# A change to a kernel

A Trainium2 kernel in Tile for eight cores. Each change is traced through the code before it is run; then its result is given, and at the end why.

## The inputs

From the reference program:

~~~python
kernel_name = 'mk_recurrent_d2_jaxref_r8_0ba7a1'
~~~

The reference program's inputs, by name, type and shape, before any split over the cores:

~~~text
L0_attn_x: bfloat16 [4, 256, 512]
L0_attn_wq: bfloat16 [512, 512]
L0_attn_wk: bfloat16 [512, 512]
L0_attn_wv: bfloat16 [512, 512]
L0_attn_wo: bfloat16 [512, 512]
L0_ffn_gate_w: bfloat16 [8, 512]
L0_ffn_gate_b: bfloat16 [8]
L0_ffn_expert_w: bfloat16 [8, 512, 512]
L0_ffn_expert_b: bfloat16 [8, 512]
L1_attn_w_qkv: bfloat16 [768, 512]
L1_attn_b_qkv: bfloat16 [768]
L1_attn_w_dense: bfloat16 [512, 512]
L1_attn_b_dense: bfloat16 [512]
L1_ffn_router_w: bfloat16 [4, 512]
L1_ffn_A: bfloat16 [4, 16, 512]
L1_ffn_B: bfloat16 [4, 512, 16]
~~~

## The kernel

This version passes the check below.

~~~python
import numpy as np
import ml_dtypes
import concourse.bass as bass
from concourse import mybir
from concourse.libnrt import (
    PhysicalAddress,
    get_dma_mask_from_physical,
    logical_to_physical_core_id,
)
F32 = mybir.dt.float32
BF = mybir.dt.bfloat16
H = mybir.dt.float16
U32 = mybir.dt.uint32
ALU = mybir.AluOpType
ACTF = mybir.ActivationFunctionType
AX = mybir.AxisListType
NEG = -1.0e30
EPS = 1e-5
def input_shard_spec():
    return {
        "L0_attn_x": (("core_a", "core_b"), None, None),
        "L0_attn_wq": ("hbm", None),
        "L0_attn_wk": ("hbm", None),
        "L0_attn_wv": ("hbm", None),
        "L1_attn_w_qkv": ("hbm", None),
        "L1_attn_b_qkv": ("hbm",),
    }
def _tables():
    p = np.arange(128)
    th = np.arange(256).astype(np.float32)
    inv = (1.0 / np.float32(1e6) ** (np.arange(0, 16, 2, dtype=np.float32) / np.float32(16))).astype(np.float32)
    fr = (th[:, None] * inv[None, :]).astype(np.float32)
    emb = np.concatenate([fr, fr], -1)
    c1, s1 = np.cos(emb), np.sin(emb)
    s1 = np.concatenate([-s1[:, :8], s1[:, 8:]], -1)
    c0, s0 = np.cos(th), np.sin(th)
    tab = np.zeros((128, 80), np.float32)
    for b in range(2):
        r = p + 128 * b
        tab[:, 3 * b], tab[:, 3 * b + 1], tab[:, 3 * b + 2] = c0[r], s0[r], -s0[r]
        tab[:, 16 + 16 * b : 32 + 16 * b] = c1[r]
        tab[:, 48 + 16 * b : 64 + 16 * b] = s1[r]
    cst = np.zeros((128, 520), np.float32)
    cst[:, 0:128] = np.eye(128)
    cst[:, 256:384] = np.where(p[None, :] > p[:, None], NEG, 0)
    cst[:, 384:512] = np.where(p[:, None] > p[None, :], NEG, 0)
    cst[:, 512:520] = np.arange(8)[None, :]
    return tab, cst.astype(ml_dtypes.bfloat16)
def _pair_target(arm):
    me = arm.logical
    rank = me % 8
    dst = me - rank + (rank ^ 1)
    ps, pd = _phys(arm, me), _phys(arm, dst)
    return PhysicalAddress.from_phys(pd), get_dma_mask_from_physical(ps, pd)
def _phys(arm, logical):
    return logical_to_physical_core_id(logical, arm.node_id_4, trn_type="TRN2")
def _to_zero(arm, rank):
    me = arm.logical - arm.logical % 8 + rank
    ps, pd = _phys(arm, me), _phys(arm, arm.logical - arm.logical % 8)
    return PhysicalAddress.from_phys(pd), get_dma_mask_from_physical(ps, pd)
def kernel(tc, ins, outs):
    nc = tc.nc
    v, s, g, te, sy = nc.vector, nc.scalar, nc.gpsimd, nc.tensor, nc.sync
    tab_np, cst_np = _tables()
    tab_d = nc.inline_tensor(tab_np, name="tab_d")
    cst_d = nc.inline_tensor(cst_np, name="cst_d")
    idh_d = nc.inline_tensor(np.eye(128, dtype=np.float16), name="idh_d")
    x = ins["L0_attn_x"]
    out = outs[0]
    groups = [list(range(8))]
    ENG = mybir.EngineType
    with (
        tc.sbuf_pool(name="one", bufs=1) as one,
        tc.sbuf_pool(name="wk", bufs=2) as wk,
        tc.psum_pool(name="psA", bufs=7) as psA,
        tc.psum_pool(name="psB", bufs=1) as psB,
    ):
        xt = [one.tile([128, 512], BF, name=f"x{b}") for b in range(2)]
        sy.dma_start(out=xt[0][:], in_=x[0, 0:128, :])
        s.dma_start(out=xt[1][:], in_=x[0, 128:256, :])
        half = s.partition_id() % 2
        xo_ = one.tile([128, 512], BF, name="xown")
        s.dma_start(out=xo_[:], in_=x[0, bass.ds(half * 128, 128), :])
        cst = one.tile([128, 520], BF, name="cst")
        idh = one.tile([128, 128], H, name="idh")
        sy.dma_start(out=idh[:], in_=idh_d[:, :])
        warm = one.tile([128, 1], F32, name="warm")
        g.memset(warm[:], 0.0)
        s.activation(warm[:], warm[:], ACTF.Tanh)
        tab = one.tile([128, 80], F32, name="tab")
        s.dma_start(out=tab[:], in_=tab_d[:, :])
        s.dma_start(out=cst[:], in_=cst_d[:, :])
        def wT(name, src, rows):
            t = one.tile([128, 4, rows], BF, name=name)
            sy.dma_start_transpose(out=t[:], in_=src)
            return t
        def wN(name, src):
            n = src.shape[0] // 128
            t = one.tile([128, n, 512], BF, name=name)
            sy.dma_start(out=t[:], in_=src.rearrange("(o p) c -> p o c", p=128))
            return t
        gw = one.tile([12, 512], BF, name="gw")
        gb = one.tile([128, 8], BF, name="gb")
        eb = one.tile([8, 512], BF, name="eb")
        bq = one.tile([1, 384], BF, name="bq")
        bd = one.tile([1, 512], BF, name="bd")
        bn = one.tile([128, 4, 4, 16], BF, name="bn")
        s.dma_start(out=gw[0:8, :], in_=ins["L0_ffn_gate_w"][:, :])
        s.dma_start(out=gw[8:12, :], in_=ins["L1_ffn_router_w"][:, :])
        s.dma_start(out=gb[:], in_=ins["L0_ffn_gate_b"][:].unsqueeze(0).to_broadcast([128, 8]))
        wkT = wT("wkT", ins["L0_attn_wk"][:, :], 256)
        wqT = wT("wqT", ins["L0_attn_wq"][:, :], 256)
        wvT = wT("wvT", ins["L0_attn_wv"][:, :], 256)
        ewT = []
        for e in range(8):
            ewT.append(wT(f"ewT{e}", ins["L0_ffn_expert_w"][e, :, :], 512))
            if e == 0:
                sy.dma_start(out=eb[:], in_=ins["L0_ffn_expert_b"][:, :])
        woT = wT("woT", ins["L0_attn_wo"][:, :], 512)
        wqkvT = wT("wqkvT", ins["L1_attn_w_qkv"][:, :], 384)
        aT = wT("aT", ins["L1_ffn_A"][:, :, :].flatten_outer_dims(), 64)
        sy.dma_start(out=bq[:], in_=ins["L1_attn_b_qkv"][:].unsqueeze(0))
        wdn = wN("wdn", ins["L1_attn_w_dense"][:, :])
        sy.dma_start(out=bd[:], in_=ins["L1_attn_b_dense"][:].unsqueeze(0))
        for e in range(4):
            sy.dma_start(out=bn[:, :, e, :], in_=ins["L1_ffn_B"][e, :, :].rearrange("(o p) r -> p o r", p=128))
        idb = cst[:, 0:128]
        triS2, triS, triT = cst[:, 128:384], cst[:, 256:384], cst[:, 384:512]
        ms = tc.manual_schedule(engines={ENG.PE, ENG.DVE, ENG.Activation, ENG.Pool})
        ms.__enter__()
        onesb = one.tile([128, 128], BF, name="onesb")
        g.memset(onesb[:], 1.0)
        kpads, qpads = [], []
        for i, val in enumerate((-4.0, -16.0)):
            kp = one.tile([128, 2, 16, 32], H, name=f"kp{i}")
            qp = one.tile([128, 2, 16, 32], H, name=f"qp{i}")
            kpads.append(kp)
            qpads.append(qp)
        ev = [one.tile([128, 7, 256], BF, name=f"ev{i}") for i in range(2)]
        def pads(i):
            g.memset(kpads[i][:], 0.0)
            g.memset(kpads[i][:, :, :, 16:17], (-4.0, -16.0)[i])
            g.memset(qpads[i][:], 0.0)
        pads(0)
        mhalf = one.tile([128, 1], F32, name="mhalf")
        v.memset(mhalf[:], -0.5)
        def rstd(mv, name):
            rs = one.tile([128, 1], F32, name="rs" + name)
            ve = wk.tile([128, 1], F32, name="ve")
            v.tensor_scalar(ve[:], mv[:, 1:2], EPS, None, op0=ALU.add)
            g.tensor_tensor(rs[:], ve[:], mhalf[:], op=ALU.pow)
            return rs
        def layernorm(src, name):
            st = wk.tile([128, 6], F32, name="st")
            mv = one.tile([128, 2], F32, name="mv" + name)
            v.bn_stats(st[:], src)
            v.bn_aggr(mv[:], st[:])
            return mv, rstd(mv, name)
        def normed(src, mv, rs, name):
            xn = one.tile([128, 512], H, name="xn" + name)
            v.tensor_scalar(xn[:], src, mv[:, 0:1], rs[:], op0=ALU.subtract, op1=ALU.mult)
            return xn
        def transpose4(dst, src, copy):
            ps = psA.tile([128, 4, 128], H, name="psa")
            for c in range(4):
                te.transpose(ps[:, c, :], src[:, c * 128 : (c + 1) * 128], idh[:])
            copy(dst, ps[:])
        def vcopy(d, a):
            v.tensor_copy(d, a)
        def scopy(d, a):
            s.activation(d, a, ACTF.Copy)
        xnT = one.tile([128, 4, 2, 128], H, name="xnT")
        mv_a, rs_a = layernorm(xt[0][:], "00")
        st1 = wk.tile([128, 6], F32, name="st")
        v.bn_stats(st1[:], xt[1][:])
        xn_a = normed(xt[0][:], mv_a, rs_a, "00")
        mv_b = one.tile([128, 2], F32, name="mv01")
        v.bn_aggr(mv_b[:], st1[:])
        rs_b = rstd(mv_b, "01")
        transpose4(xnT[:, :, 0, :], xn_a[:], vcopy)
        xn_b = normed(xt[1][:], mv_b, rs_b, "01")
        transpose4(xnT[:, :, 1, :], xn_b[:], vcopy)
        va0 = one.tile([128, 2, 16, 17], H, name="va0")
        g.memset(va0[:, :, :, 16:17], 1.0)
        va1 = one.tile([128, 2, 4, 17], H, name="va1")
        g.memset(va1[:, :, :, 16:17], 1.0)
        iota8 = one.tile([128, 8], F32, name="iota8")
        g.tensor_copy(iota8[:], cst[:, 512:520])
        for t in ev:
            g.memset(t[:], 0.0)
        def proj(w, b):
            ps = psA.tile([128, 256], F32, name="psa")
            for c in range(4):
                te.matmul(ps[:], lhsT=xnT[:, c, b, :], rhs=w[:, c, :], start=c == 0, stop=c == 3)
            return ps
        def rope0(ps, b, pad, between):
            pv = ps[:].rearrange("p (h n t) -> p h n t", n=8, t=2)
            a = wk.tile([128, 16, 8, 2], F32, name="ra")
            s.activation(a[:], pv, ACTF.Copy, scale=tab[:, 3 * b : 3 * b + 1])
            o = pad[:, b, :, 0:16].rearrange("p h (n t) -> p h n t", t=2)
            v.scalar_tensor_tensor(o[:, :, :, 0], pv[:, :, :, 1], tab[:, 3 * b + 2 : 3 * b + 3], a[:, :, :, 0], op0=ALU.mult, op1=ALU.add)
            between()
            v.scalar_tensor_tensor(o[:, :, :, 1], pv[:, :, :, 0], tab[:, 3 * b + 1 : 3 * b + 2], a[:, :, :, 1], op0=ALU.mult, op1=ALU.add)
            between()
        def turn(dst, pad, b, scale, copy):
            ps = psA.tile([128, 4, 128], H, name="psa")
            for c in range(4):
                te.transpose(ps[:, c, :], pad[:, b, 4 * c : 4 * c + 4, :].rearrange("p h r -> p (h r)"), idh[:])
            if copy is s:
                s.activation(dst[:, :, b, :], ps[:], ACTF.Copy, scale=scale)
            else:
                v.tensor_scalar(dst[:, :, b, :], ps[:], scale, None, op0=ALU.mult)
        gT = one.tile([128, 4, 12], BF, name="gT")
        xTo = one.tile([128, 4, 128], BF, name="xTo")
        def top(lg):
            m8 = wk.tile([128, 8], F32, name="m8")
            i8 = wk.tile([128, 8], U32, name="i8")
            f8 = wk.tile([128, 8], F32, name="f8")
            v.max(m8[:], lg)
            yield
            v.max_index(i8[:], m8[:], lg)
            yield
            v.tensor_copy(f8[:], i8[:])
            yield
            tops.append((m8, f8))
        tops = []
        oh = one.tile([128, 8], BF, name="oh")
        psls = []
        def gate_steps():
            st = wk.tile([128, 6], F32, name="st")
            mv0 = one.tile([128, 2], F32, name="mvown")
            v.bn_stats(st[:], xo_[:])
            yield
            v.bn_aggr(mv0[:], st[:])
            yield
            rs0 = rstd(mv0, "own")
            yield
            psl = psls[0]
            t8 = wk.tile([128, 8], F32, name="t8")
            v.tensor_scalar(t8[:], psl[:, 1, :], mv0[:, 0:1], None, op0=ALU.mult)
            yield
            lg = wk.tile([128, 8], F32, name="lg")
            v.tensor_tensor(lg[:], psl[:, 0, :], t8[:], op=ALU.subtract)
            yield
            v.scalar_tensor_tensor(lg[:], lg[:], rs0[:], gb[:], op0=ALU.mult, op1=ALU.add)
            yield
            yield from top(lg[:])
            v.tensor_scalar(oh[:], iota8[:], tops[0][1][:, 0:1], None, op0=ALU.is_equal)
            yield
        gate = gate_steps()
        def gstep():
            next(gate, 0)
        def nop():
            pass
        kT0 = one.tile([128, 4, 2, 128], H, name="kT0")
        qT0 = one.tile([128, 4, 2, 128], H, name="qT0")
        pk0 = proj(wkT, 0)
        rope0(pk0, 0, kpads[0], nop)
        pq0 = proj(wqT, 0)
        rope0(pq0, 0, qpads[0], nop)
        psg = psB.tile([128, 4, 12], BF, name="psb")
        for c in range(4):
            te.transpose(psg[:, c, :], gw[:, c * 128 : (c + 1) * 128], cst[0:12, 0:12])
        scopy(gT[:], psg[:])
        turn(kT0, kpads[0], 0, 1.0, s)
        pk1 = proj(wkT, 1)
        psx = psB.tile([128, 4, 128], BF, name="psb")
        for c in range(4):
            te.transpose(psx[:, c, :], xo_[:, c * 128 : (c + 1) * 128], idb)
        turn(qT0, qpads[0], 0, 0.25, v)
        rope0(pk1, 1, kpads[0], nop)
        scopy(xTo[:], psx[:])
        pq1 = proj(wqT, 1)
        for _ in range(3):
            gstep()
        psl = psB.tile([128, 2, 8], F32, name="psb")
        psls.append(psl)
        for c in range(4):
            te.matmul(psl[:, 1, :], lhsT=onesb[:], rhs=gT[:, c, 0:8], start=c == 0, stop=c == 3)
        for c in range(4):
            te.matmul(psl[:, 0, :], lhsT=xTo[:, c, :], rhs=gT[:, c, 0:8], start=c == 0, stop=c == 3, skip_group_check=True)
        rope0(pq1, 1, qpads[0], gstep)
        def vproj():
            ps = psB.tile([128, 2, 256], F32, name="psb")
            for b in range(2):
                for c in range(4):
                    te.matmul(ps[:, b, :], lhsT=xnT[:, c, b, :], rhs=wvT[:, c, :], start=c == 0, stop=c == 3, skip_group_check=True)
            scopy(va0[:, :, :, 0:16], ps[:].rearrange("p b (h d) -> p b h d", d=16))
        rows = [slice(32 * i, 32 * i + 32) for i in range(4)]
        class attention:
            def __init__(self, name, kT, qT, qpad, scale, va_of):
                self.kT, self.qT, self.qpad, self.scale, self.va = kT, qT, qpad, scale, va_of
                self.ctx = one.tile([128, 2, 256], H, name="ctx" + name)
                self.ctxT = one.tile([128, 2, 2, 128], H, name="ctxT" + name)
                self.qTm = one.tile([128, 4, 2, 128], H, name="qTm" + name)
                self.p0, self.p1 = [None] * 4, {}
            def quad(self, n=4):
                return [psA.tile([128, 2, 2, 128], F32, name="psa") for _ in range(n)]
            def mask(self, ps, tri, part):
                for gg in range(len(ps)):
                    d = ps[gg][:].rearrange("p a b k -> p (a b) k") if part is None else ps[gg][:, :, part, :]
                    te.matmul(d, lhsT=idb, rhs=tri.unsqueeze(1).to_broadcast([128, d.shape[1], 128]), start=True, stop=False, skip_group_check=True)
            def pre(self):
                self.ps0 = self.quad()
                self.mask(self.ps0, triS, None)
            def s_b0(self, f, mid):
                ps = self.ps0
                for c in range(4):
                    for gg in range(4):
                        te.matmul(ps[gg][:, c // 2, c % 2, :], lhsT=self.qT[rows[gg], c, 0, :], rhs=self.kT[rows[gg], c, 0, :], start=False, stop=True, skip_group_check=True)
                mid()
                qp = self.qpad[:, 0, :, 16].rearrange("p (c g) -> p c g", g=4)
                for gg in range(4):
                    v.tensor_reduce(qp[:, :, gg], ps[gg][:].rearrange("p a b k -> p (a b) k"), axis=AX.X, op=ALU.max)
                    f(0)
            def s_b1(self, x):
                ps = self.quad()
                self.mask(ps, triS, 1)
                for cc in range(2):
                    for gg in range(4):
                        te.matmul(ps[gg][:, cc, :, :], lhsT=self.qT[rows[gg], 2 * x + cc, 1, :], rhs=self.kT[rows[gg], 2 * x + cc, :, :], start=False, stop=True, skip_group_check=True)
                qp = self.qpad[:, 1, 8 * x : 8 * x + 8, 16].rearrange("p (c g) -> p c g", g=4)
                for gg in range(4):
                    v.tensor_reduce(qp[:, :, gg], ps[gg][:].rearrange("p c b k -> p c (b k)"), axis=AX.X, op=ALU.max)
            def m_t(self, b, c0, c1):
                pm = psB.tile([128, c1 - c0, 128], H, name="psb")
                for c in range(c0, c1):
                    te.transpose(pm[:, c - c0, :], self.qpad[:, b, 4 * c : 4 * c + 4, :].rearrange("p h r -> p (h r)"), idh[:])
                s.activation(self.qTm[:, c0:c1, b, :], pm[:], ACTF.Copy, scale=self.scale)
            def t_b0(self):
                ps = self.quad()
                self.mask(ps, triT, None)
                for c in range(4):
                    for gg in range(4):
                        te.matmul(ps[gg][:, c // 2, c % 2, :], lhsT=self.kT[rows[gg], c, 0, :], rhs=self.qTm[rows[gg], c, 0, :], start=False, stop=True, skip_group_check=True)
                for gg in range(4):
                    pt = wk.tile([128, 4, 128], H, name=f"p0{gg}")
                    s.activation(pt[:], ps[gg][:].rearrange("p a b k -> p (a b) k"), ACTF.Exp)
                    self.p0[gg] = pt
            def t_b1(self, x):
                ps = self.quad()
                self.mask(ps, triT, 1)
                for cc in range(2):
                    for kb in range(2):
                        for gg in range(4):
                            te.matmul(ps[gg][:, cc, kb, :], lhsT=self.kT[rows[gg], 2 * x + cc, kb, :], rhs=self.qTm[rows[gg], 2 * x + cc, 1, :], start=False, stop=True, skip_group_check=True)
                for gg in range(4):
                    pt = wk.tile([128, 2, 2, 128], H, name=f"p1{gg}")
                    s.activation(pt[:], ps[gg][:], ACTF.Exp)
                    self.p1[x, gg] = pt
            def norm(self, po, b, h0, n):
                rec = wk.tile([128, 16], F32, name="rec")
                v.reciprocal(rec[:, 0:n], po[:, 0:n, 16])
                v.tensor_tensor(self.ctx[:, b, 16 * h0 : 16 * (h0 + n)].rearrange("p (h d) -> p h d", d=16), po[:, 0:n, 0:16], rec[:, 0:n].unsqueeze(2).to_broadcast([128, n, 16]), op=ALU.mult)
            def pv_b0(self):
                po = psA.tile([128, 16, 17], F32, name="psa")
                for gg in range(4):
                    for c in range(4):
                        te.matmul(po[:, 4 * c + gg, :], lhsT=self.p0[gg][:, c, :], rhs=self.va(0, 4 * c + gg), start=True, stop=True, skip_group_check=True)
                self.norm(po, 0, 0, 16)
            def pv_b1(self, x):
                po = psA.tile([128, 8, 17], F32, name="psa")
                for gg in range(4):
                    for cc in range(2):
                        hl = 4 * cc + gg
                        for kb in range(2):
                            te.matmul(po[:, hl, :], lhsT=self.p1[x, gg][:, cc, kb, :], rhs=self.va(kb, 8 * x + hl), start=kb == 0, stop=kb == 1, skip_group_check=True)
                self.norm(po, 1, 8 * x, 8)
            def ctx_t(self, b):
                pc = psB.tile([128, 2, 128], H, name="psb")
                for x in range(2):
                    te.transpose(pc[:, x, :], self.ctx[:, b, x * 128 : (x + 1) * 128], idh[:])
                scopy(self.ctxT[:, b, :, :], pc[:])
            def run(self, f, mid, scale):
                self.s_b0(f, mid)
                self.s_b1(0)
                f(1)
                self.m_t(0, 0, 4)
                self.t_b0()
                f(2)
                self.s_b1(1)
                f(3)
                self.m_t(1, 0, 2)
                self.t_b1(0)
                self.pv_b0()
                f(4)
                self.m_t(1, 2, 4)
                self.t_b1(1)
                f(5)
                self.pv_b1(0)
                self.ctx_t(0)
                f(6)
                self.pv_b1(1)
                f(7)
                self.ctx_t(1)
                return self.ctxT
        ohT = one.tile([8, 128], BF, name="ohT")
        ohB = one.tile([128, 8, 128], H, name="ohB")
        xe = one.tile([128, 8, 4, 128], H, name="xe")
        psy = psA.tile([128, 512], F32, name="psa")
        hg = g.partition_id() % 2
        def moe_steps():
            pso = psB.tile([8, 128], BF, name="psb")
            te.transpose(pso[:], oh[:], idb)
            scopy(ohT[:], pso[:])
            for i in range(2):
                psd = psB.tile([128, 4, 128], F32, name="psb")
                for e in range(4):
                    te.matmul(psd[:, e, :], lhsT=oh[:, 4 * i + e : 4 * i + e + 1].to_broadcast([128, 128]), rhs=idb, start=True, stop=True, skip_group_check=True)
                scopy(ohB[:, 4 * i : 4 * i + 4, :], psd[:])
                for e in range(4 * i, 4 * i + 4):
                    g.tensor_tensor(xe[:, e, :, :].unsqueeze(2), xnT[:, :, bass.ds(hg, 1), :], ohB[:, e, :].unsqueeze(1).unsqueeze(1).to_broadcast([128, 4, 1, 128]), op=ALU.mult)
                yield
            te.matmul(psy[:], lhsT=ohT[:], rhs=eb[:], start=True, stop=False)
            for e in range(8):
                for c in range(4):
                    te.matmul(psy[:], lhsT=xe[:, e, c, :], rhs=ewT[e][:, c, :], start=False, stop=(e == 7 and c == 3))
                    yield
        def flipw(dst, src, n, cc):
            ps = psA.tile([128, n, 128], BF, name="psa")
            for ob in range(n):
                te.transpose(ps[:, ob, :], src[:, ob, cc * 128 : (cc + 1) * 128], idb)
            scopy(dst[:, cc, :], ps[:].rearrange("p n o -> p (n o)"))
        wdT = one.tile([128, 4, 512], BF, name="wdT")
        bT = one.tile([64, 512], BF, name="bT")
        moe = moe_steps()
        def fill(n):
            for _ in range(n):
                if next(moe, 0) == 0:
                    break
        def fill0(i):
            fill((0, 2, 3, 5, 6, 6, 4, 3)[i])
        def mid0():
            turn(kT0, kpads[0], 1, 1.0, s)
            turn(qT0, qpads[0], 1, 0.25, s)
            for _ in range(8):
                gstep()
            fill(2)
            vproj()
        att0 = attention("0", kT0, qT0, qpads[0], 0.25, lambda b, h: va0[:, b, h, :])
        att0.pre()
        cT0 = att0.run(fill0, mid0, 0.25)
        def silu_u(ps, name):
            th = wk.tile([128, 512], F32, name="th")
            s.activation(th[:], ps, ACTF.Tanh, scale=0.5)
            u = wk.tile([128, 512], F32, name="u")
            v.scalar_tensor_tensor(u[:], th[:], 1.0, ps, op0=ALU.add, op1=ALU.mult)
            return u
        cF = [one.tile([128, 4, 128], H, name=f"cF{i}") for i in range(2)]
        xF = one.tile([128, 2, 4, 128], H, name="xF")
        g.tensor_copy(ev[0][0:1, 0, 0:1], woT[0:1, 0, 0:1])
        g.tensor_copy(ev[0][0:1, 0, 1:2], wqkvT[0:1, 0, 0:1])
        g.tensor_copy(ev[0][0:1, 0, 2:3], aT[0:1, 0, 0:1])
        cc_cm = tc.collective(replica_groups=groups, shared_outs=[cF[0][:], cF[1][:], xF[:], ev[0][:], ev[1][:]], sems=5)
        coll = cc_cm.__enter__()
        pads(1)
        def swap(k, dst_of, src_of, own_src_of):
            sem = coll.sems[k]
            for arm in tc.SwitchCoreId([ENG.Pool], n=512):
                pa, mask = _pair_target(arm)
                h = (arm.logical % 8) & 1
                coll.remote_dma(dst_of(h), src_of(1 - h), remote_sem=sem, pid=pa.pnc, routing_id=pa.rid, dma_engine_mask=mask)
                g.tensor_copy(dst_of(h), own_src_of(h))
                coll.wait_inc(sem, bin(mask).count("1"), acquire=[dst_of(1 - h)])
        swap(0, lambda h: cF[0][:, 2 * h : 2 * h + 2, :], lambda b: cT0[:, b, :, :], lambda b: cT0[:, b, :, :])
        fill(40)
        u0 = silu_u(psy[:], "0")
        pss = [psA.tile([128, 256], F32, name="psa") for _ in range(2)]
        for hh in range(2):
            for c in range(4):
                te.matmul(pss[hh][:], lhsT=cF[0][:, c, :], rhs=woT[:, c, 256 * hh : 256 * hh + 256], start=c == 0, stop=c == 3)
        def gate_w(u, ps, hh):
            w = wk.tile([128, 256], F32, name="w")
            v.scalar_tensor_tensor(w[:], u[:, 256 * hh : 256 * hh + 256], 0.5, ps, op0=ALU.mult, op1=ALU.mult)
            return w
        x1 = one.tile([128, 512], F32, name="x1")
        st2 = wk.tile([128, 2, 6], F32, name="st2")
        w = [None, None]
        w[0] = gate_w(u0, pss[0][:], 0)
        w[1] = gate_w(u0, pss[1][:], 1)
        for hh in range(2):
            cs = slice(256 * hh, 256 * hh + 256)
            v.tensor_tensor(x1[:, cs], w[hh][:], xo_[:, cs], op=ALU.add)
        for hh in range(2):
            v.bn_stats(st2[:, hh, :], x1[:, 256 * hh : 256 * hh + 256])
        mv1 = one.tile([128, 2], F32, name="mv1")
        v.bn_aggr(mv1[:], st2[:])
        rs1 = rstd(mv1, "1")
        xn1 = normed(x1[:], mv1, rs1, "1")
        psb_ = psA.tile([64, 512], BF, name="psa")
        for ob in range(4):
            te.transpose(psb_[:, ob * 128 : (ob + 1) * 128], bn[:, ob, :, :].rearrange("p e r -> p (e r)"), idb)
        scopy(bT[:], psb_[:])
        for cc in range(4):
            flipw(wdT, wdn, 4, cc)
        pq = []
        for b in range(2):
            ps = psA.tile([128, 4, 6, 16], F32, name="psa")
            te.matmul(ps[:].rearrange("p k m d -> p (k m d)"), lhsT=onesb[0:1, :], rhs=bq[:], start=True, stop=False)
            pq.append(ps)
        xn1T = one.tile([128, 4, 128], H, name="xn1T")
        transpose4(xn1T[:], xn1[:], vcopy)
        swap(1, lambda h: xF[:, h, :, :], lambda b: xn1T[:], lambda b: xn1T[:])
        psr = psB.tile([128, 2, 64], F32, name="psb")
        for c in range(4):
            te.matmul(psr[:, 0, :], lhsT=xn1T[:, c, :], rhs=aT[:, c, :], start=c == 0, stop=c == 3)
        for c in range(4):
            te.matmul(psr[:, 1, 0:4], lhsT=xn1T[:, c, :], rhs=gT[:, c, 8:12], start=c == 0, stop=c == 3)
        lg4 = one.tile([128, 8], F32, name="lg4")
        g.memset(lg4[:], -3.0e38)
        v.tensor_copy(lg4[:, 0:4], psr[:, 1, 0:4])
        for _ in top(lg4[:]):
            pass
        m8, f8 = tops[1]
        df = wk.tile([128, 4], F32, name="df")
        v.tensor_tensor(df[:, 0:1], m8[:, 1:2], m8[:, 0:1], op=ALU.subtract)
        s.activation(df[:, 1:2], df[:, 0:1], ACTF.Exp)
        v.tensor_scalar(df[:, 2:3], df[:, 1:2], 1.0, None, op0=ALU.add)
        v.reciprocal(df[:, 3:4], df[:, 2:3])
        g4 = wk.tile([128, 2, 4], F32, name="g4")
        v.tensor_scalar(df[:, 2:3], df[:, 3:4], 4.0, None, op0=ALU.mult)
        v.tensor_scalar(g4[:, 0, :], iota8[:, 0:4], f8[:, 1:2], df[:, 1:2], op0=ALU.is_equal, op1=ALU.mult)
        v.scalar_tensor_tensor(g4[:, 1, :], iota8[:, 0:4], f8[:, 0:1], g4[:, 0, :], op0=ALU.is_equal, op1=ALU.add)
        v.tensor_scalar(g4[:, 0, :], g4[:, 1, :], df[:, 2:3], None, op0=ALU.mult)
        mid = wk.tile([128, 4, 16], BF, name="mid")
        v.tensor_tensor(mid[:], psr[:, 0, :].rearrange("p (e r) -> p e r", e=4), g4[:, 0, :].unsqueeze(2).to_broadcast([128, 4, 16]), op=ALU.mult)
        midT = wk.tile([64, 128], BF, name="midT")
        def lora_steps():
            psm = psB.tile([64, 128], BF, name="psb")
            te.transpose(psm[:], mid[:].rearrange("p e r -> p (e r)"), idb)
            scopy(midT[:], psm[:])
            yield
            te.matmul(psd1[:], lhsT=midT[:], rhs=bT[:], start=True, stop=True)
            yield
        psd1 = psA.tile([128, 512], F32, name="psa")
        kT1 = one.tile([128, 4, 2, 128], H, name="kT1")
        qT1 = one.tile([128, 4, 2, 128], H, name="qT1")
        att1 = attention("1", kT1, qT1, qpads[1], 1.0 / 16, lambda b, h: va1[:, b, h // 4, :])
        att1.pre()
        for b in range(2):
            pf = pq[b][:].rearrange("p k m d -> p (k m d)")
            for c in range(4):
                te.matmul(pf, lhsT=xF[:, b, c, :], rhs=wqkvT[:, c, :], start=False, stop=c == 3)
        def rope1(b):
            ps = pq[b]
            c16, s16 = tab[:, 16 + 16 * b : 32 + 16 * b], tab[:, 48 + 16 * b : 64 + 16 * b]
            def bc(a, n):
                return a.unsqueeze(1).unsqueeze(1).to_broadcast([128, 4, 5, n])
            t1 = wk.tile([128, 4, 5, 16], H, name="r1")
            t2 = wk.tile([128, 4, 5, 16], H, name="r2")
            v.tensor_tensor(t1[:], ps[:, :, 0:5, :], bc(c16, 16), op=ALU.mult)
            v.tensor_tensor(t2[:, :, :, 0:8], ps[:, :, 0:5, 8:16], bc(s16[:, 0:8], 8), op=ALU.mult)
            v.tensor_tensor(t2[:, :, :, 8:16], ps[:, :, 0:5, 0:8], bc(s16[:, 8:16], 8), op=ALU.mult)
            g.tensor_tensor(
                kpads[1][:, b, :, :].rearrange("p (k i) d -> p k i d", k=4)[:, :, :, 0:16],
                t1[:, :, 4:5, :].to_broadcast([128, 4, 4, 16]), t2[:, :, 4:5, :].to_broadcast([128, 4, 4, 16]), op=ALU.add)
            v.tensor_tensor(qpads[1][:, b, :, :].rearrange("p (k i) d -> p k i d", k=4)[:, :, :, 0:16], t1[:, :, 0:4, :], t2[:, :, 0:4, :], op=ALU.add)
            s.activation(va1[:, b, :, 0:16], ps[:, :, 5, :], ACTF.Copy)
        rope1(0)
        turn(qT1, qpads[1], 0, 1.0 / 16, v)
        turn(kT1, kpads[1], 0, 1.0, s)
        rope1(1)
        def mid1():
            turn(qT1, qpads[1], 1, 1.0 / 16, s)
            turn(kT1, kpads[1], 1, 1.0, s)
        lora = lora_steps()
        def fill1(i):
            if 0 < i < 3:
                next(lora, 0)
        cT1 = att1.run(fill1, mid1, 1.0 / 16)
        swap(2, lambda h: cF[1][:, 2 * h : 2 * h + 2, :], lambda b: cT1[:, b, :, :], lambda b: cT1[:, b, :, :])
        u1 = silu_u(psd1[:], "1")
        pss1 = [psA.tile([128, 256], F32, name="psa") for _ in range(2)]
        for hh in range(2):
            te.matmul(pss1[hh][:], lhsT=onesb[0:1, :], rhs=bd[:, 256 * hh : 256 * hh + 256], start=True, stop=False)
        for hh in range(2):
            for c in range(4):
                te.matmul(pss1[hh][:], lhsT=cF[1][:, c, :], rhs=wdT[:, c, 256 * hh : 256 * hh + 256], start=False, stop=c == 3)
        for hh in range(2):
            cs = slice(256 * hh, 256 * hh + 256)
            xo = one.tile([128, 256], BF, name=f"xo{hh}")
            wh = gate_w(u1, pss1[hh][:], hh)
            v.tensor_tensor(xo[:], wh[:], x1[:, cs], op=ALU.add)
            for arm in tc.SwitchCoreId([ENG.Pool], n=512):
                rank = arm.logical % 8
                if rank == 0:
                    total = sum(bin(_to_zero(arm, r)[1]).count("1") for r in range(1, 8))
                    coll.wait_inc(coll.sems[3 + hh], total, acquire=[ev[hh][:]])
                else:
                    pa, mask = _to_zero(arm, rank)
                    coll.remote_dma(ev[hh][:, rank - 1, :], xo[:], remote_sem=coll.sems[3 + hh], pid=pa.pnc, routing_id=pa.rid, dma_engine_mask=mask)
            flat = out[:, :, :].rearrange("b (h p) f -> p (b h) f", p=128)
            sy.dma_start(out=flat[:, 0, cs], in_=xo[:])
            (sy, s)[hh].dma_start(out=flat[:, 1:8, cs], in_=ev[hh][:])
        ms.__exit__(None, None, None)
        cc_cm.__exit__(None, None, None)
~~~

## The check

Each version is built for the chip and then run in the instruction-level simulator with its race detector on. The run must end, and the outputs must be finite and agree with the reference within bounds. A version can fail by a data race, a semaphore race, a deadlock, NaN or inf, wrong values, a read of memory that it has not written, or a refusal by the build. The simulator fills memory that was never written with NaN and refuses most reads of bytes that still belong to an earlier tile. Tile gives a tile its slot at its first write; tiles of one tag take their slots in the order in which the code first writes them, while other ready work may be reordered; a deadlock over slots is found when the kernel is built.

## Change 1, to the kernel above

~~~diff
--- before.py
+++ after.py
@@ -224,7 +224,8 @@
             yield
             tops.append((m8, f8))
         tops = []
-        oh = one.tile([128, 8], BF, name="oh")
+        oh = one.tile([128, 8], F32, name="oh")
+        ohb = one.tile([128, 8], BF, name="ohb")
         psls = []
         def gate_steps():
             st = wk.tile([128, 6], F32, name="st")
@@ -246,6 +247,7 @@
             yield
             yield from top(lg[:])
             v.tensor_scalar(oh[:], iota8[:], tops[0][1][:, 0:1], None, op0=ALU.is_equal)
+            g.tensor_copy(ohb[:], oh[:])
             yield
         gate = gate_steps()
         def gstep():
@@ -394,28 +396,33 @@
                 f(7)
                 self.ctx_t(1)
                 return self.ctxT
+        xnTo = one.tile([128, 4, 1, 128], H, name="xnTo")
+        hg = g.partition_id() % 2
+        g.tensor_copy(xnTo[:], xnT[:, :, bass.ds(hg, 1), :])
         ohT = one.tile([8, 128], BF, name="ohT")
-        ohB = one.tile([128, 8, 128], H, name="ohB")
-        xe = one.tile([128, 8, 4, 128], H, name="xe")
-        psy = psA.tile([128, 512], F32, name="psa")
-        hg = g.partition_id() % 2
+        yacc = one.tile([128, 512], F32, name="yacc")
         def moe_steps():
+            for e in range(8):
+                ps = psA.tile([128, 512], F32, name="psa")
+                for c in range(4):
+                    te.matmul(ps[:], lhsT=xnTo[:, c, 0, :], rhs=ewT[e][:, c, :], start=c == 0, stop=c == 3)
+                    if c == 3:
+                        ye = yacc if e == 0 else wk.tile([128, 512], F32, name="ye")
+                        s.activation(ye[:], ps[:], ACTF.Copy, scale=oh[:, e : e + 1])
+                        if e == 0:
+                            yield
+                            continue
+                        (v if e == 7 else g).tensor_tensor(yacc[:], yacc[:], ye[:], op=ALU.add)
+                    yield
+        def moe_bias():
             pso = psB.tile([8, 128], BF, name="psb")
-            te.transpose(pso[:], oh[:], idb)
+            te.transpose(pso[:], ohb[:], idb)
             scopy(ohT[:], pso[:])
-            for i in range(2):
-                psd = psB.tile([128, 4, 128], F32, name="psb")
-                for e in range(4):
-                    te.matmul(psd[:, e, :], lhsT=oh[:, 4 * i + e : 4 * i + e + 1].to_broadcast([128, 128]), rhs=idb, start=True, stop=True, skip_group_check=True)
-                scopy(ohB[:, 4 * i : 4 * i + 4, :], psd[:])
-                for e in range(4 * i, 4 * i + 4):
-                    g.tensor_tensor(xe[:, e, :, :].unsqueeze(2), xnT[:, :, bass.ds(hg, 1), :], ohB[:, e, :].unsqueeze(1).unsqueeze(1).to_broadcast([128, 4, 1, 128]), op=ALU.mult)
-                yield
-            te.matmul(psy[:], lhsT=ohT[:], rhs=eb[:], start=True, stop=False)
-            for e in range(8):
-                for c in range(4):
-                    te.matmul(psy[:], lhsT=xe[:, e, c, :], rhs=ewT[e][:, c, :], start=False, stop=(e == 7 and c == 3))
-                    yield
+            ps = psA.tile([128, 512], F32, name="psa")
+            te.matmul(ps[:], lhsT=ohT[:], rhs=eb[:], start=True, stop=True)
+            ye = wk.tile([128, 512], F32, name="ye")
+            scopy(ye[:], ps[:])
+            g.tensor_tensor(yacc[:], yacc[:], ye[:], op=ALU.add)
         def flipw(dst, src, n, cc):
             ps = psA.tile([128, n, 128], BF, name="psa")
             for ob in range(n):
@@ -429,14 +436,17 @@
                 if next(moe, 0) == 0:
                     break
         def fill0(i):
-            fill((0, 2, 3, 5, 6, 6, 4, 3)[i])
+            if i == 1:
+                vproj()
+                moe_bias()
+            fill((0, 4, 4, 4, 4, 4, 2, 2)[i])
         def mid0():
             turn(kT0, kpads[0], 1, 1.0, s)
-            turn(qT0, qpads[0], 1, 0.25, s)
             for _ in range(8):
                 gstep()
-            fill(2)
-            vproj()
+            fill(4)
+            turn(qT0, qpads[0], 1, 0.25, s)
+            fill(4)
         att0 = attention("0", kT0, qT0, qpads[0], 0.25, lambda b, h: va0[:, b, h, :])
         att0.pre()
         cT0 = att0.run(fill0, mid0, 0.25)
@@ -464,7 +474,7 @@
                 coll.wait_inc(sem, bin(mask).count("1"), acquire=[dst_of(1 - h)])
         swap(0, lambda h: cF[0][:, 2 * h : 2 * h + 2, :], lambda b: cT0[:, b, :, :], lambda b: cT0[:, b, :, :])
         fill(40)
-        u0 = silu_u(psy[:], "0")
+        u0 = silu_u(yacc[:], "0")
         pss = [psA.tile([128, 256], F32, name="psa") for _ in range(2)]
         for hh in range(2):
             for c in range(4):
~~~

### Trace

1. The diff, hunk by hunk.
 - `oh` becomes F32; a BF tile `ohb` [128, 8] is added in `one`.
 - `gate_steps` adds `g.tensor_copy(ohb[:], oh[:])`.
 - `xnTo` [128,4,1,128] H and `yacc` [128,512] F32 are added; `ohB`, `xe` and the psA tile `psy` go. `moe_steps` now uses one psA tile per expert, an ACT evacuation into `yacc` or `wk` tag "ye" (2 slots), and adds on Pool (on DVE for e == 7). `moe_bias` uses a psB tile, a psA tile and a "ye" tile.
 - `fill0` and `mid0` get new counts, and `vproj` moves to `f(1)`.
 - `silu_u` reads `yacc[:]` instead of `psy[:]`.

2. Is `oh` written before the first evacuation reads it? The yields of `gate_steps` are bn_stats 1, bn_aggr 2, rstd 3, t8 4, subtract 5, scalar_tensor_tensor 6, `top` 7 to 9, and the one-hot 10. Before the attention there are 3 calls plus 2 from `rope0(pq1, 1, qpads[0], gstep)`. `mid0` makes 8 more, and the fifth of them writes `oh` and `ohb`. `tops.append` runs on that same resume, before `tops[0][1]` is read. `fill(4)` follows the loop, so the reader comes after the writer in the code. `ohb` is first read in `moe_bias`, at `f(1)`.

3. Operand legality.
 - `s.activation(ye[:], ps[:], ACTF.Copy, scale=oh[:, e : e + 1])` takes an F32 per-partition scale. The Trainium skill's ScalarE page gives scale as an immediate or a per-partition pointer, with PSUM input allowed.
 - The Pool adds use `yacc` and `ye`, both in SBUF, so the rule that GpSimd cannot touch PSUM is kept. The bias also goes through `scopy(ye[:], ps[:])` before its Pool add.
 - The matmul pairs H `xnTo` with BF `ewT`; the output [128, 512] F32 is 2048 bytes, exactly one bank.
 - `te.transpose(pso[:], ohb[:], idb)` has BF in, BF identity and BF out. This is why `ohb` exists, and the F32 `oh` never reaches the PE.

4. Does `xnTo` hold the right block? The source `xnT[:, :, bass.ds(hg, 1), :]` has shape [128,4,1,128], the destination's shape. `hg` is partition id mod 2, and `xo_` uses the same half. Both blocks of `xnT` are written by the two `transpose4` calls, earlier in the code than the copy. The slice with a register offset spans only the free dimension, so partitions are untouched.

5. Loop counts. `moe_steps` yields four times per expert: for e = 0 at c = 3 it evacuates, yields and continues; for the others it adds, then yields. The total is 32.
 - `mid0`: 4 + 4, covering e0 and e1.
 - `f(0)`, called four times: 0.
 - `f(1)` to `f(5)`: 4 each, covering e2 to e6.
 - `f(6)`: 2, so e7 has c = 0 and 1; `f(7)`: 2, so e7 has c = 2 and 3.
 The sum is 8 + 20 + 4 = 32. `yield` gives None, and None == 0 is false, so `fill` does not stop early. The later `fill(40)` only meets exhaustion. `f(1)` is called once, so the bias is added once.

6. Values. `yacc` starts as oh_0·(xn W_0), written in full by ACT, so no memset is needed. Then come e1 (Pool), the bias (Pool), e2 to e6 (Pool) and e7 (DVE). The old form scaled the input by the same 0/1 factor; scaling the F32 result gives the same sum. Each group opens with `start=c == 0` in its own bank, so no other group's bits are cleared, including e7's tile, which stays open across `pv_b1(1)`.

7. Slots of psA (7). In `mid0` the live tiles are four quads, the kT turn, e0, the qT turn and then e1, eight in sequence. Can e1 get a slot? The kT turn is released by an ACT copy that needs only earlier PE work. e0 is released by an ACT evacuation that needs `oh` from DVE, and the DVE gate steps need `psl`, whose matmuls are earlier on PE. Even if e1 had to wait for the first quad, that quad's `tensor_reduce` depends on s_b0 matmuls issued before `mid()`, not on e1, and no DVE instruction before it needs e1. No cycle forms.

8. Later psA use. At `f(1)` the bias tile and e2 follow the four s_b1(0) quads, whose reduces are already in the code. For `t_b0`, the exponentials come later on ACT than the bias and e2 evacuations, which need only earlier PE matmuls. At `f(6)` e7 holds one slot while `pv_b1(1)` takes another; its `norm` on DVE precedes the e7 add. Of seven slots enough come back. Dropping `psy` also frees the slot it held until `u0`.

9. psB has one slot. Its order becomes psl, vproj, pso, m_t. `psl` is last read by gate step 5, inside `mid0`. The tiles of `vproj` and `pso` are each drained by an ACT copy right after their PE writes, before `m_t(0, 0, 4)`. `va0` is written by that `vproj` before `pv_b0` reads it.

10. "ye" has two slots, in the order e1, bias, e2, ..., e7. The third ACT write waits for the Pool add of e1. That add needs ACT's `yacc` write for e0 and its own `ye`, both earlier. Pool holds only the `ohb` copy and these adds in that stretch, and no remote wait stands before them: `swap(0, ...)` comes after `att0.run`. e7, the last, goes on DVE, which waits for the Pool add of e6 and ACT's e7 copy, both already issued. ACT's `ctx_t(1)` copy comes afterwards and depends only on earlier work.

11. Cross-engine sharing of `yacc`: ACT writes, Pool adds, DVE adds, then ACT and DVE read in `silu_u`. They are ordinary tile accesses, so the dependency tracking supplies the semaphores. `coll` semaphores are untouched.

12. Space: removed 2048 (`ohB`) + 8192 (`xe`) bytes per partition; added 1024 (`xnTo`) + 2048 (`yacc`) + 4096 ("ye") plus the small tile `ohb`. The total shrinks.

13. Weighing. No fault was found. The riskiest new access is the e1 tile taken while four quads are unread; `turn(kT0, kpads[0], 1, 1.0, s)`, whose ACT copy frees a slot, closes it, and the quad reduces do not depend on e1. The next riskiest, the mixed-engine accumulation into `yacc`, is closed by ordinary tile dependencies, with every Pool add ahead of the swap's wait. The forecast is a pass.

Verdict before the run: it passes the check (chance of passing: 90 in 100).

### Result

The version passed the check.

## Why change 1 passed

A near version read memory that it had not written, or went out of bounds:

~~~text
concourse.bass_interp.WorkerFailure: Worker process crashed during simulation: 1 (exit code 1), 2 (exit code 1), 3 (exit code 1), 4 (exit code 1), 5 (exit code 1), 6 (exit code 1), 7 (exit code 1), 8 (exit code 1)
Worker 1 raised RuntimeError: Attempt to read data for sbuf tensor yacc_317 (id: 74) accessed memory that's uninitialized
(The other workers' errors are in this exception's `raised`, and on stderr.)
~~~

From that version to this one:

~~~diff
--- before.py
+++ after.py
@@ -408,6 +408,9 @@
                     te.matmul(ps[:], lhsT=xnTo[:, c, 0, :], rhs=ewT[e][:, c, :], start=c == 0, stop=c == 3)
                     if c == 3:
-                        ye = wk.tile([128, 512], F32, name="ye")
+                        ye = yacc if e == 0 else wk.tile([128, 512], F32, name="ye")
                         s.activation(ye[:], ps[:], ACTF.Copy, scale=oh[:, e : e + 1])
+                        if e == 0:
+                            yield
+                            continue
                         (v if e == 7 else g).tensor_tensor(yacc[:], yacc[:], ye[:], op=ALU.add)
                     yield
@@ -418,5 +421,7 @@
             ps = psA.tile([128, 512], F32, name="psa")
             te.matmul(ps[:], lhsT=ohT[:], rhs=eb[:], start=True, stop=True)
-            scopy(yacc[:], ps[:])
+            ye = wk.tile([128, 512], F32, name="ye")
+            scopy(ye[:], ps[:])
+            g.tensor_tensor(yacc[:], yacc[:], ye[:], op=ALU.add)
         def flipw(dst, src, n, cc):
             ps = psA.tile([128, n, 128], BF, name="psa")
~~~

The easiest place to break was the first access to `yacc`. `mid0` calls `fill(4)` before `run` reaches `f(1)`, so expert 0 finishes before `moe_bias()` is entered, and no memset covers `yacc`. The line that keeps it right is `ye = yacc if e == 0 else wk.tile([128, 512], F32, name="ye")`. ACT then writes all 512 columns on 128 partitions through `s.activation(ye[:], ps[:], ...)`, and `continue` skips the add for that expert. Every later term, the bias included, is an add onto written bytes.

In the near version expert 0 also used a "ye" tile and went on to `tensor_tensor(yacc[:], yacc[:], ye[:], op=ALU.add)`, while the only initialising write, `scopy(yacc[:], ps[:])`, came later at `f(1)`. The message names a read of uninitialized `yacc`; the reader is likely the Pool add of expert 0. That plain copy would also have overwritten experts 0 and 1 (not run). The second hunk turns it into a "ye" copy and an add.

The rule comes from the check: memory must be written before it is read. Tile orders conflicting accesses to the same memory as the code writes them and does not move a later initialiser ahead of an earlier reader. The simulator pass settles nothing about the chip.

The trace in hindsight. Step 6 decided it: `yacc` is "written in full by ACT, so no memset is needed", with the bias as an add after it. Step 5's count of 32 steps, with two experts inside `mid0`, supports that order. Step 9 is false where it says "`psl` is last read by gate step 5, inside `mid0`": three `gstep()` calls plus the two in `rope0(pq1, 1, qpads[0], gstep)` make five, so step 5 runs in that `rope0`, before `att0.pre()`. Step 8 says too much where the bias and e2 evacuations "need only earlier PE matmuls": the e2 evacuation also reads `oh` and, as step 10 says, waits for the "ye" slot that the Pool add of e1 frees. Step 13 ranked the slot for expert 1 as the riskiest place; the near version's run points to the first write of `yacc`. The pass settles the slot questions of steps 7 to 10 for the build and simulator.

To carry over. When a sum moves from PSUM accumulation to an SBUF accumulator fed by a generator, unroll the calls to find which term reaches the accumulator first, and check that this term overwrites it and every later one adds.
